# A change to a kernel

A Trainium2 kernel in Tile for eight cores. Each change is traced through the code before it is run; then its result is given, and at the end why.

## The reference

~~~python
import numpy as np
import jax
import jax.numpy as jnp
def _softmax(x, axis=-1):
    return jax.nn.softmax(x, axis=axis)
def _gelu(x):
    return jax.nn.gelu(x, approximate=True)
def _silu(x):
    return jax.nn.silu(x)
def _sigmoid(x):
    return jax.nn.sigmoid(x)
def _layernorm(x, axis=-1, eps=1e-05):
    m = jnp.mean(x, axis=axis, keepdims=True)
    v = jnp.var(x, axis=axis, keepdims=True)
    return (x - m) / jnp.sqrt(v + eps)
def _scatter_add(tgt, idx, src, axis=0):
    return tgt.at[idx].add(src)
def _segment_sum(src, seg, n):
    return jax.ops.segment_sum(src, seg, n)
kernel_name = 'mk_prb_d1_jaxref_r4_38bd3c'
def setup_float32(seed: int=0):
    np.random.seed(seed)
    _w = jnp.asarray
    def _L0_attn_setup():
        import jax, jax.numpy as jnp
        import numpy as np
        K_FACTOR = 0.5
        key = jax.random.key(0)
        k1, k2, k3, k4 = jax.random.split(key, 4)
        B, S, H, I = (1, 512, 1024, 2752)
        x = jax.random.normal(k1, (B, S, H), dtype=jnp.float32)
        w_gate = jax.random.normal(k2, (I, H), dtype=jnp.float32) * 0.02
        w_up = jax.random.normal(k3, (I, H), dtype=jnp.float32) * 0.02
        w_down = jax.random.normal(k4, (H, I), dtype=jnp.float32) * 0.02
        return {'x': x, 'w_gate': w_gate, 'w_up': w_up, 'w_down': w_down}
    _L0_attn_in = _L0_attn_setup()
    def _L0_ffn_setup():
        import jax, jax.numpy as jnp
        import numpy as np
        HID, INT, LAT, NE, K = (1024, 2048, 512, 8, 2)
        LN_EPS = 1e-05
        def _layernorm(x, gamma, beta):
            mu = jnp.mean(x, axis=-1, keepdims=True)
            var = jnp.var(x, axis=-1, keepdims=True)
            return (x - mu) * jax.lax.rsqrt(var + LN_EPS) * gamma + beta
        key = jax.random.key(0)
        ks = jax.random.split(key, 8)
        s = lambda d: 1.0 / np.sqrt(d)
        return {'hidden_states': jax.random.normal(ks[0], (4, 512, HID), jnp.float32), 'gate_w': jax.random.normal(ks[1], (HID, NE), jnp.float32) * s(HID), 'up_w': jax.random.normal(ks[2], (HID, INT), jnp.float32) * s(HID), 'down_w': jax.random.normal(ks[3], (INT, HID), jnp.float32) * s(INT), 'fc1_w': jax.random.normal(ks[4], (HID, LAT), jnp.float32) * s(HID), 'fc2_w': jax.random.normal(ks[5], (LAT, HID), jnp.float32) * s(LAT), 'expert_w': jax.random.normal(ks[6], (LAT, LAT), jnp.float32), 'ln_gamma': jnp.ones((HID,), jnp.float32), 'ln_beta': jnp.zeros((HID,), jnp.float32)}
    _L0_ffn_in = _L0_ffn_setup()
    _d = {'L0_attn_x': _L0_attn_in['x'], 'L0_attn_w_gate': _L0_attn_in['w_gate'], 'L0_attn_w_up': _L0_attn_in['w_up'], 'L0_attn_w_down': _L0_attn_in['w_down'], 'L0_ffn_gate_w': _L0_ffn_in['gate_w'], 'L0_ffn_up_w': _L0_ffn_in['up_w'], 'L0_ffn_down_w': _L0_ffn_in['down_w'], 'L0_ffn_fc1_w': _L0_ffn_in['fc1_w'], 'L0_ffn_fc2_w': _L0_ffn_in['fc2_w'], 'L0_ffn_expert_w': _L0_ffn_in['expert_w'], 'L0_ffn_ln_gamma': _L0_ffn_in['ln_gamma'], 'L0_ffn_ln_beta': _L0_ffn_in['ln_beta']}
    _x0 = _d['L0_attn_x']
    _d['L0_attn_x'] = jax.random.normal(jax.random.fold_in(jax.random.key(0), 1), (4, 512, 1024), dtype=_x0.dtype)
    del _x0
    return _d
def reference_float32(L0_attn_x, L0_attn_w_gate, L0_attn_w_up, L0_attn_w_down, L0_ffn_gate_w, L0_ffn_up_w, L0_ffn_down_w, L0_ffn_fc1_w, L0_ffn_fc2_w, L0_ffn_expert_w, L0_ffn_ln_gamma, L0_ffn_ln_beta):
    def _L0_attn_ref(x, w_gate, w_up, w_down):
        import jax, jax.numpy as jnp
        import numpy as np
        K_FACTOR = 0.5
        s = jax.nn.silu(jnp.einsum('bsh,ih->bsi', x, w_gate))
        B, S, I = s.shape
        k = int(K_FACTOR * I)
        _, idx = jax.lax.top_k(-jnp.abs(s), k)
        flat = s.reshape(B * S, I)
        rows = jnp.arange(B * S)[:, None]
        flat = flat.at[rows, idx.reshape(B * S, k)].set(0.0)
        s = flat.reshape(B, S, I)
        s = s * jnp.einsum('bsh,ih->bsi', x, w_up)
        return jnp.einsum('bsi,hi->bsh', s, w_down)
    def _L0_ffn_ref(hidden_states, gate_w, up_w, down_w, fc1_w, fc2_w, expert_w, ln_gamma, ln_beta):
        import jax, jax.numpy as jnp
        import numpy as np
        HID, INT, LAT, NE, K = (1024, 2048, 512, 8, 2)
        LN_EPS = 1e-05
        def _layernorm(x, gamma, beta):
            mu = jnp.mean(x, axis=-1, keepdims=True)
            var = jnp.var(x, axis=-1, keepdims=True)
            return (x - mu) * jax.lax.rsqrt(var + LN_EPS) * gamma + beta
        logits = jnp.einsum('bsh,he->bse', hidden_states, gate_w)
        routing_weights, selected_experts = jax.lax.top_k(logits, K)
        h = jax.nn.relu(jnp.einsum('bsh,hi->bsi', hidden_states, up_w)) ** 2
        shared_out = jnp.einsum('bsi,ih->bsh', h, down_w)
        x_latent = jnp.einsum('bsh,hl->bsl', hidden_states, fc1_w)
        expert_out = jnp.einsum('bsl,lm->bsm', x_latent, expert_w)
        moe_out = expert_out * jnp.sum(routing_weights, axis=-1, keepdims=True)
        routed_out = jnp.einsum('bsl,lh->bsh', moe_out, fc2_w)
        return _layernorm(shared_out + routed_out, ln_gamma, ln_beta)
    x = L0_attn_x
    xn = _layernorm(x, axis=-1)
    x = x + _L0_attn_ref(xn, L0_attn_w_gate, L0_attn_w_up, L0_attn_w_down) + _L0_ffn_ref(xn, L0_ffn_gate_w, L0_ffn_up_w, L0_ffn_down_w, L0_ffn_fc1_w, L0_ffn_fc2_w, L0_ffn_expert_w, L0_ffn_ln_gamma, L0_ffn_ln_beta)
    return x
_drawn_inputs = setup_float32
def setup_float32(seed=0):
    import zlib
    import numpy as np
    out = dict(_drawn_inputs(seed))
    spreads = {'L0_ffn_ln_gamma': (1.0, 0.2), 'L0_ffn_ln_beta': (0.0, 0.1)}
    factors = {}
    for name, (base, spread) in spreads.items():
        noise = np.random.default_rng([zlib.crc32(name.encode()), seed]).standard_normal(out[name].shape)
        drawn = base * np.exp(spread * noise) if base else spread * noise
        out[name] = jnp.asarray(drawn.astype(out[name].dtype))
    for name, factor in factors.items():
        out[name] = (out[name] * factor).astype(out[name].dtype)
    return out
def setup_inputs():
    return {k: jnp.asarray(v).astype(jnp.bfloat16) for k, v in setup_float32(0).items()}
def reference(**inputs):
    out = reference_float32(**{k: v.astype(jnp.float32) for k, v in inputs.items()})
    return jax.tree.map(lambda v: v.astype(jnp.bfloat16), out)
~~~

## The kernel

This version passes the check below.

~~~python
from concourse import mybir
import concourse.bass as bass
from concourse.libnrt import PhysicalAddress, get_dma_mask_from_physical, logical_to_physical_core_id
AF = mybir.ActivationFunctionType
ALU = mybir.AluOpType
BF = mybir.dt.bfloat16
F32 = mybir.dt.float32
I16 = mybir.dt.int16
KB = 1024
I_DIM = 2752
NCH = 22
KEEP0 = 1376
FIRST, SECOND = 1, 0
PARTS = (
    (FIRST, 0, 512),
    (FIRST, 512, 512),
    (SECOND, 0, 256),
    (SECOND, 256, 256),
    (SECOND, 512, 128),
    (SECOND, 640, 128),
    (SECOND, 768, 128),
)
HALVES = (slice(0, 64), slice(64, 128))
ALL = slice(0, 128)
STORES = (
    (FIRST, 0, 256, ALL),
    (FIRST, 256, 256, ALL),
    (FIRST, 512, 512, ALL),
    (SECOND, 0, 256, ALL),
    (SECOND, 256, 256, ALL),
    (SECOND, 512, 256, ALL),
    (SECOND, 768, 256, HALVES[0]),
    (SECOND, 768, 256, HALVES[1]),
)
NCHUNKS = [(0, 256), (256, 256), (512, 512), (1024, 512), (1536, 512), (2048, 512), (2560, 192)]
GP = [(0, 256), (256, 256), (512, 512), (1024, 512), (1536, 512), (2048, 512), (2560, 192)]
DP = [(0, 8), (8, 15), (15, 22)]
UP = [(2560, 192), (0, 256), (256, 512), (768, 512), (1280, 512), (1792, 512), (2304, 256)]
NWARM = 18
GROUPS = [list(range(8))]
def input_shard_spec():
    a8 = ("core_a", "core_b", "hbm")
    return {
        "L0_attn_x": (("core_a", "core_b"), "hbm", None),
        "L0_attn_w_gate": (None, a8),
        "L0_attn_w_up": (None, a8),
        "L0_attn_w_down": (a8, None),
        "L0_ffn_fc1_w": (a8, None),
    }
def kernel(tc, ins, outs):
    nc = tc.nc
    x_d = ins["L0_attn_x"][0, :, :].rearrange("(t p) h -> p t h", p=128)
    with tc.sbuf_pool(name="arena", bufs=1) as ar, tc.sbuf_pool(name="small", bufs=1) as sm, tc.psum_pool(
        name="mm", bufs=8
    ) as pm, tc.manual_schedule():
        gT = ar.tile([128, 8, I_DIM + 8], BF, name="gT", offset=0)
        dT = ar.tile([128, 8, NCH, 128], BF, name="dT", offset=0)
        uT = ar.tile([128, 8, I_DIM], BF, name="uT", offset=44 * KB)
        fin = ar.tile([128, 2, 8, 1024], BF, name="fin", offset=44 * KB)
        y = ar.tile([128, 2, 1024], F32, name="y", offset=76 * KB)
        upw = ar.tile([128, 8, 2048], BF, name="upw", offset=88 * KB)
        dnw = [ar.tile([128, 4, 1024], BF, name="dnw%d" % i, offset=(88 + 8 * i) * KB) for i in range(4)]
        fold = ar.tile([128, 8, 512], BF, name="fold", offset=56 * KB)
        fold_r = ar.tile([128, 512], BF, name="fold_r", offset=64 * KB)
        fc2 = ar.tile([128, 4, 1024], BF, name="fc2", offset=48 * KB)
        sfd = ar.tile([128, 2 * NCH + 7, 128], BF, name="sfd", offset=128 * KB)
        SO = (0, NCH + 1)
        sT = [sfd[:, o : o + NCH, :] for o in SO]
        f_T = sfd[:, 2 * NCH + 1 : 2 * NCH + 5, :]
        S0 = 128 * KB + 256 * (2 * NCH + 7)
        W5 = 5632
        AB = 2 * I_DIM
        s_s = ar.tile([128, NCH * 128 + 128], BF, name="s0", offset=S0)
        s_f = ar.tile([128, NCH * 128 + 768], BF, name="s1", offset=S0 + W5 + 256)
        s_t = [s_s, s_f]
        u_x = [s_s[:, 2816:2944], s_f[:, 3456:3584]]
        rl = ar.tile([128, 2, 512], BF, name="rl", offset=S0 + W5 + 256)
        S0 += 256 + 1536
        ab = [ar.tile([128, I_DIM], BF, name="ab%d" % t, offset=S0 + 2 * W5 + t * AB) for t in range(2)]
        pT = ar.tile([128, NCH, 256], BF, name="pT", offset=S0 + 2 * W5 + 2 * AB)
        junk = [ar.tile([128, I_DIM], BF, name="junk%d" % t, offset=S0 + 4 * W5 + (2 + t) * AB) for t in range(2)]
        gam = ar.tile([128, 1024], BF, name="gam", offset=124 * KB)
        bet = ar.tile([128, 1024], BF, name="bet", offset=126 * KB)
        rows = ar.tile([128, 2, 1024], BF, name="rows", offset=84 * KB)
        g_T = ar.tile([128, I_DIM], BF, name="g_T", offset=S0 + 4 * W5 + 3 * AB)
        u_T = ar.tile([128, I_DIM], BF, name="u_T", offset=S0 + 4 * W5 + 4 * AB)
        d_T = ar.tile([128, NCH, 128], BF, name="d_T", offset=S0 + 4 * W5 + 4 * AB)
        R0 = S0 + 5 * W5 + 4 * AB
        xT = ar.tile([128, 8, 256], BF, name="xT", offset=R0)
        hT = ar.tile([128, 16, 256], BF, name="hT", offset=R0 + 4 * KB)
        exw = ar.tile([128, 4, 512], BF, name="exw", offset=116 * KB)
        eo = ar.tile([128, 4, 256], BF, name="eo", offset=84 * KB)
        x1 = ar.tile([128, 2, 1024], BF, name="x1", offset=120 * KB)
        xj = ar.tile([128, 4, 512], BF, name="xj", offset=S0 + 2 * W5)
        xr = ar.tile([128, 8, 258], BF, name="xr", offset=S0 + 2 * W5 + AB)
        P0 = S0 + 2 * W5 + 2 * AB
        muB = ar.tile([128, 256], F32, name="muB", offset=P0)
        dhi = ar.tile([128, 2, 128], BF, name="dhi", offset=P0 + KB)
        dlo = ar.tile([128, 2, 128], BF, name="dlo", offset=P0 + KB + 512)
        z = [ar.tile([128, 256], F32, name="z%d" % b, offset=P0 + (2 + b) * KB) for b in range(2)]
        idn = sm.tile([128, 128], BF, name="idn")
        ones = sm.tile([128, 128], BF, name="ones")
        G0 = S0 + 4 * W5 + 2 * AB
        diag = ar.tile([128, 128], BF, name="diag", offset=G0)
        thrB = [ar.tile([128, 128], BF, name="thrB%d" % t, offset=G0 + 256 * (t + 1)) for t in range(2)]
        mhalf = sm.tile([128, 1], F32, name="mhalf")
        st = sm.tile([128, 2, 2, 6], F32, name="st")
        mv = sm.tile([128, 2, 2], F32, name="mv")
        rstd = sm.tile([128, 2], F32, name="rstd")
        mean = sm.tile([128, 2, 2], F32, name="mean")
        mu = sm.tile([128, 2], F32, name="mu")
        ncs = sm.tile([128, 4], F32, name="ncs")
        rs = sm.tile([128, 2], F32, name="rs")
        rs2 = sm.tile([128, 2], F32, name="rs2")
        lg = sm.tile([128, 2, 8], F32, name="lg")
        t8 = sm.tile([128, 2, 8], F32, name="t8")
        rw = sm.tile([128, 2], F32, name="rw")
        cand = sm.tile([128, 1], F32, name="cand")
        cnt = sm.tile([128, 1], F32, name="cnt")
        okb = sm.tile([128, 1], F32, name="okb")
        nb = sm.tile([128, 1], F32, name="nb")
        asum = sm.tile([128, 1], F32, name="asum")
        q = sm.tile([128, 1], F32, name="q")
        scr = sm.tile([128, 16], BF, name="scr")
        thr = [sm.tile([128, 1], I16, name="thr%d" % t) for t in range(2)]
        def after(first, load):
            tc.add_manual_dep(
                load.ins,
                first.ins.name,
                mybir.DependencyInfo(mybir.DependencyClass.Sync, mybir.DependencyReason.DATA),
                reason="behind the exchange",
            )
        upw_d = ins["L0_ffn_up_w"][:, :].rearrange("(c p) f -> p c f", p=128)
        def upw_load(lo, n, c=0, cn=8):
            return nc.sync.dma_start(out=upw[:, c : c + cn, lo : lo + n], in_=upw_d[:, c : c + cn, lo : lo + n])
        for t in range(2):
            for h in range(2):
                nc.sync.dma_start(out=x1[:, t, 512 * h : 512 * h + 512], in_=x_d[:, t, 512 * h : 512 * h + 512])
        for c in range(0, 8, 2):
            upw_load(0, 256, c, 2)
        upw_load(256, 256, 0, 4)
        upw_load(256, 256, 4, 4)
        for i, n in enumerate(("L0_ffn_ln_gamma", "L0_ffn_ln_beta")):
            nc.sync.dma_start(out=rows[0:1, i, :], in_=ins[n][None, :])
        upw_load(512, 256, 0, 4)
        upw_load(512, 256, 4, 4)
        upw_load(768, 256)
        upw_load(1024, 256)
        upw_load(1280, 256, 0, 4)
        nc.sync.dma_start_transpose(out=g_T[:, None, :], in_=ins["L0_attn_w_gate"][:, :])
        upw_load(1280, 256, 4, 4)
        upw_load(1536, 256, 0, 4)
        upw_load(1536, 256, 4, 4)
        upw_load(1792, 256, 0, 4)
        def mm_tile():
            return pm.tile([128, 512], F32, name="mmp")
        def tr_tile():
            return pm.tile([128, 8, 128], BF, name="mmp")
        nc.gpsimd.memset(ones[:], 1.0)
        nc.gpsimd.memset(idn[:], 0.0)
        nc.gpsimd.affine_select(
            out=idn[:], in_=idn[:], pattern=[[-1, 128]], compare_op=ALU.not_equal, fill=1.0, base=0, channel_multiplier=1
        )
        nc.gpsimd.memset(mhalf[:], -0.5)
        nc.vector.memset(xr[:, :, 256:257], -1.0)
        nc.vector.memset(cand[:], 16384.0)
        nc.vector.memset(nb[:], 0.5 - 16384.0)
        def bn(src, t, c):
            nc.vector.bn_stats(out=st[:, t, c, :], in_=src[:, t, 512 * c : 512 * c + 512])
        def ln_scale(t, dst):
            r = dst[:, t : t + 1]
            nc.vector.bn_aggr(out=mv[:, t, :], in_=st[:, t, :, :])
            nc.gpsimd.tensor_scalar(out=r, in0=mv[:, t, 1:2], scalar1=1e-5, scalar2=None, op0=ALU.add)
            nc.gpsimd.tensor_tensor(out=r, in0=r, in1=mhalf[:], op=ALU.pow)
        def ln_norm(dst, src, t, lo=0, hi=1024, op1=ALU.mult):
            nc.vector.tensor_scalar(
                out=dst[:, t, lo:hi],
                in0=src[:, t, lo:hi],
                scalar1=mv[:, t, 0:1],
                scalar2=rstd[:, t : t + 1],
                op0=ALU.subtract,
                op1=op1,
            )
        warm = mm_tile()
        for i in range(NWARM):
            nc.tensor.matmul(warm[:, 0:128], lhsT=ones[:], rhs=ones[:], start=(i == 0), stop=(i == NWARM - 1))
        def x_sum(t, h):
            sl = slice(512 * h, 512 * h + 512)
            nc.vector.tensor_scalar(
                out=xj[:, 2 * t + h, :],
                in0=x1[:, t, sl],
                scalar1=1.0 / 1024,
                scalar2=None,
                op0=ALU.mult,
                op1=ALU.add,
                accum_out=mean[:, t, h : h + 1],
            )
        def x_transpose(t, c, n):
            tp = tr_tile()
            for k in range(n):
                h = 128 * (c + k)
                nc.tensor.transpose(tp[:, k, :], x1[:, t, h : h + 128], idn[:])
            return tp
        tps = {}
        for t, h in ((0, 0), (0, 1), (1, 0)):
            x_sum(t, h)
        for t, c, n in ((0, 0, 4), (0, 4, 4), (1, 0, 2), (1, 2, 2), (1, 4, 4)):
            tps[t, c] = x_transpose(t, c, n)
        for t, c, n in ((0, 0, 4), (1, 0, 2), (1, 2, 2), (0, 4, 4), (1, 4, 4)):
            ev = nc.vector.tensor_copy if (t, c) == (1, 0) else nc.scalar.copy
            ev(out=xr[:, c : c + n, 128 * t : 128 * t + 128], in_=tps[t, c][:, 0:n, :])
        x_sum(1, 1)
        nc.vector.tensor_tensor(out=mu[:], in0=mean[:, :, 0], in1=mean[:, :, 1], op=ALU.add)
        for t in range(2):
            nc.vector.tensor_scalar(
                out=dhi[:, t, :], in0=idn[:], scalar1=mu[:, t : t + 1], scalar2=None, op0=ALU.mult
            )
        for t in range(2):
            nc.vector.scalar_tensor_tensor(
                out=dlo[:, t, :], in0=idn[:], scalar=mu[:, t : t + 1], in1=dhi[:, t, :], op0=ALU.mult, op1=ALU.subtract
            )
        def x_var(t):
            bn(x1, t, 0)
            bn(x1, t, 1)
            ln_scale(t, rs)
        x_var(0)
        def raw_mm(ps, i, cs):
            for c in cs:
                nc.tensor.matmul(
                    ps[:, 0:257],
                    lhsT=upw[:, c, 128 * i : 128 * i + 128],
                    rhs=xr[:, c, 0:257],
                    start=(c == 0),
                    stop=(c == 7),
                )
        early = [mm_tile() for i in range(4)]
        for c in (0, 2):
            for i in range(2):
                raw_mm(early[i], i, range(c, c + 2))
        ps = mm_tile()
        for t in range(2):
            for k, d in enumerate((dhi, dlo)):
                nc.tensor.matmul(
                    ps[:, 128 * t : 128 * t + 128], lhsT=ones[:], rhs=d[:, t, :], start=(k == 0), stop=(k == 1)
                )
        nc.scalar.copy(out=muB[:], in_=ps[:, 0:256])
        for c in (4, 6):
            for i in range(2):
                raw_mm(early[i], i, range(c, c + 2))
        for cs in (range(4), range(4, 8)):
            for i in range(2, 4):
                raw_mm(early[i], i, cs)
        for c in range(0, 8, 2):
            nc.vector.tensor_tensor(
                out=xT[:, c : c + 2, :],
                in0=xr[:, c : c + 2, 0:256],
                in1=muB[:, None, :].to_broadcast([128, 2, 256]),
                op=ALU.subtract,
            )
        x_var(1)
        nc.gpsimd.tensor_tensor(out=rs2[:], in0=rs[:], in1=rs[:], op=ALU.mult)
        for i, ps in enumerate(early):
            nc.scalar.copy(out=ncs[:, i : i + 1], in_=ps[:, 256:257])
            nc.vector.scalar_tensor_tensor(
                out=z[i % 2][:], in0=muB[:], scalar=ncs[:, i : i + 1], in1=ps[:, 0:256], op0=ALU.mult, op1=ALU.add
            )
            nc.vector.scalar_tensor_tensor(
                out=hT[:, i, :], in0=z[i % 2][:], scalar=0.0, in1=z[i % 2][:], op0=ALU.max, op1=ALU.mult
            )
        def gcast(cc, k, dst, src, o, n):
            inc = cc.remote_dma_broadcast_einops(
                dst[:, :, o : o + n], src[:, o : o + n], remote_sem=cc.sems[k], repeat="R p f -> S p R f"
            )
            cc.wait_inc(cc.sems[k], inc, acquire=[dst[:, :, o : o + n]])
        with tc.collective(replica_groups=GROUPS, shared_outs=[gT[:, :, 0:I_DIM]], sems=len(GP)) as cc:
            for i, (o, n) in enumerate(GP):
                gcast(cc, i, gT, g_T, o, n)
        nc.gpsimd.partition_broadcast(gam[:], rows[0:1, 0, :])
        nc.gpsimd.partition_broadcast(bet[:], rows[0:1, 1, :])
        g_in = nc.gpsimd.tensor_copy(out=scr[:, 0:11], in_=gT[:, 0, 0:I_DIM:256])
        def up_mm(ps, j, b, lo, n, cs=range(8), at=None):
            at = 256 * b if at is None else at
            i = 2 * j + b
            for c in cs:
                m = nc.tensor.matmul(
                    ps[:, at + lo : at + lo + n],
                    lhsT=upw[:, c, 128 * i : 128 * i + 128],
                    rhs=xT[:, c, lo : lo + n],
                    start=(c == 0),
                    stop=(c == 7),
                )
            return m
        def up_out(ps, j):
            a = nc.scalar.activation(out=rl[:, j % 2, :], in_=ps[:], func=AF.Relu)
            nc.vector.tensor_tensor(
                out=hT[:, 2 * j : 2 * j + 2, :].rearrange("p a b -> p (a b)"), in0=ps[:], in1=rl[:, j % 2, :], op=ALU.mult
            )
            return a
        def up_split(j):
            split = [mm_tile() for b in range(2)]
            for cs in (range(4), range(4, 8)):
                for b in range(2):
                    m = up_mm(split[b], j, b, 0, 256, cs, 0)
                if (j, cs[0]) == (5, 0):
                    after(m, upw_load(1792, 256, 4, 4))
            for b, ps in enumerate(split):
                r = rl[:, j % 2, 256 * b : 256 * b + 256]
                nc.scalar.activation(out=r, in_=ps[:, 0:256], func=AF.Relu)
                nc.vector.tensor_tensor(out=hT[:, 2 * j + b, :], in0=ps[:, 0:256], in1=r, op=ALU.mult)
        up_split(2)
        for j in range(3, 5):
            ps = mm_tile()
            for b in range(2):
                up_mm(ps, j, b, 0, 256)
            up_out(ps, j)
        for j in range(5, 8):
            up_split(j)
        def proj(t, w, o, n):
            ps = mm_tile()
            for c in range(8):
                nc.tensor.matmul(
                    ps[:, 0:n],
                    lhsT=xT[:, c, 128 * t : 128 * t + 128],
                    rhs=w[:, c, o : o + n],
                    start=(c == 0),
                    stop=(c == 7),
                )
            return ps
        def gate(t, k):
            o, n = NCHUNKS[k]
            ps = proj(t, gT, o, n if n > 192 else 200)
            if n == 192:
                nc.vector.tensor_copy(out=lg[:, t, :], in_=ps[:, 192:200])
            for lo, m, at in ((0, n, o),) if n > 192 else ((0, 192, o), (128, 64, o + 192)):
                a = nc.scalar.activation(out=s_t[t][:, at : at + m], in_=ps[:, lo : lo + m], func=AF.Silu, scale=rs[:, t : t + 1])
            nc.vector.tensor_scalar(
                out=ab[t][:, o : o + n].bitcast(I16),
                in0=s_t[t][:, o : o + n].bitcast(I16),
                scalar1=0x7FFF,
                scalar2=None,
                op0=ALU.bitwise_and,
            )
            return a
        def d_search(t):
            bit = 16384
            while bit >= 1:
                nc.vector.tensor_scalar(
                    out=junk[0][:].bitcast(I16),
                    in0=ab[t][:].bitcast(I16),
                    scalar1=cand[:],
                    scalar2=None,
                    op0=ALU.is_lt,
                    op1=ALU.add,
                    accum_out=cnt[:],
                )
                nc.vector.tensor_scalar(
                    out=okb[:], in0=cnt[:], scalar1=float(KEEP0), scalar2=float(bit), op0=ALU.is_le, op1=ALU.mult
                )
                last = bit == 1
                nc.vector.scalar_tensor_tensor(
                    out=thr[t][:] if last else cand[:],
                    in0=okb[:],
                    scalar=-1.0 if last else -bit / 2.0,
                    in1=cand[:],
                    op0=ALU.add,
                    op1=ALU.add,
                )
                bit //= 2
                yield
        def a_search(t):
            bit = 16384
            while bit >= 1:
                nc.scalar.activation(
                    out=junk[1][:], in_=ab[t][:].bitcast(I16), func=AF.Sign, bias=nb[:], scale=1.0, accum_out=asum[:]
                )
                nc.scalar.activation(out=q[:], in_=asum[:], func=AF.Sign, bias=1.0, scale=1.0)
                if bit > 1:
                    nc.scalar.activation(out=nb[:], in_=q[:], func=AF.Identity, bias=nb[:], scale=-bit / 2.0)
                bit //= 2
                yield
        ds, as_ = d_search(FIRST), a_search(SECOND)
        def dstep(n=1):
            for _ in range(n):
                next(ds, None)
        def astep(n=1):
            for _ in range(n):
                next(as_, None)
        for k in range(3):
            sent = gate(SECOND, k)
            gate(FIRST, k)
        after(
            sent,
            nc.sync.dma_start(
                out=gT[:, :, I_DIM : I_DIM + 8], in_=ins["L0_ffn_gate_w"][:, :].rearrange("(c p) f -> p c f", p=128)
            ),
        )
        nc.sync.dma_start(out=s_f[:, 2816:3328], in_=ins["L0_ffn_fc1_w"][:, :])
        for at in (3328, 3392):
            nc.sync.dma_start(out=s_f[:, at : at + 64], in_=ins["L0_attn_w_down"][:, 2688:2752])
        for k in range(3, 7):
            gate(SECOND, k)
        astep()
        gate(FIRST, 3)
        astep()
        gate(FIRST, 4)
        gate(FIRST, 5)
        gate(FIRST, 6)
        def after_u(load):
            after(u_in, load)
        dnw_d = ins["L0_ffn_down_w"][:, :].rearrange("(c p) f -> p c f", p=128)
        def dnw_load(i, lo=0, hi=4):
            return nc.sync.dma_start(out=dnw[i][:, lo:hi, :], in_=dnw_d[:, 4 * i + lo : 4 * i + hi, :])
        after(sent, dnw_load(0, 0, 2))
        after(g_in, nc.sync.dma_start_transpose(out=u_T[:, None, :], in_=ins["L0_attn_w_up"][:, :]))
        dnw_load(0, 2, 4)
        with tc.collective(replica_groups=GROUPS, shared_outs=[uT[:]], sems=len(UP)) as cc:
            for i, (o, n) in enumerate(UP):
                gcast(cc, i, uT, u_T, o, n)
        u_in = nc.gpsimd.tensor_copy(out=scr[:, 0:6], in_=uT[:, 0, 200:I_DIM:500])
        def u_rows(ps, i, at):
            for c in range(8):
                nc.tensor.matmul(
                    ps[:, at : at + 256],
                    lhsT=uT[:, c, 128 * i : 128 * i + 128],
                    rhs=xT[:, c, :],
                    start=(c == 0),
                    stop=(c == 7),
                )
        for jj in range(-1, 10):
            ps = mm_tile()
            if jj < 0:
                for t in range(2):
                    for c in range(8):
                        nc.tensor.matmul(
                            ps[:, 256 + 64 * t : 320 + 64 * t],
                            lhsT=xT[:, c, 128 * t : 128 * t + 128],
                            rhs=uT[:, c, 2688:2752],
                            start=(c == 0),
                            stop=(c == 7),
                        )
                u_rows(ps, 20, 0)
                for t in range(2):
                    for at in (0, 64):
                        nc.scalar.copy(out=u_x[t][:, at : at + 64], in_=ps[:, 256 + 64 * t : 320 + 64 * t])
                ev = nc.scalar.copy(out=pT[:, 20, :], in_=ps[:, 0:256])
                exw_d = ins["L0_ffn_expert_w"][:, :].rearrange("(c p) f -> p c f", p=128)
                after(ev, nc.sync.dma_start(out=exw[:], in_=exw_d))
            else:
                u_rows(ps, 2 * jj, 0)
                u_rows(ps, 2 * jj + 1, 256)
                ev = nc.scalar.copy(out=pT[:, 2 * jj : 2 * jj + 2, :].rearrange("p a b -> p (a b)"), in_=ps[:])
                if jj == 2:
                    after(ev, dnw_load(1, 0, 2))
                    dnw_load(1, 2, 4)
                    after_u(nc.sync.dma_start_transpose(out=sfd[:, NCH + 1 :, :], in_=s_f[:]))
                    after_u(nc.sync.dma_start_transpose(out=d_T[:, 0:21, :], in_=ins["L0_attn_w_down"][:, 0:2688]))
                    after_u(nc.sync.dma_start_transpose(out=sfd[:, 0 : NCH + 1, :], in_=s_s[:]))
                    nc.gpsimd.tensor_copy(out=d_T[:, 21, :], in_=sfd[:, 2 * NCH + 5, :])
                    for t, c in ((FIRST, 2 * NCH + 6), (SECOND, NCH)):
                        nc.gpsimd.tensor_copy(out=pT[:, 21, 128 * t : 128 * t + 128], in_=sfd[:, c, :])
                    dnw_load(2, 0, 2)
                    dnw_load(2, 2, 4)
            if jj % 2:
                astep()
        ps = mm_tile()
        for k in range(4):
            nc.tensor.matmul(ps[:], lhsT=f_T[:, k, :], rhs=exw[:, k, :], start=(k == 0), stop=(k == 3))
        fold_out = nc.scalar.copy(out=fold_r[:], in_=ps[:])
        with tc.collective(replica_groups=GROUPS, shared_outs=[dT[:], fold[:]], sems=len(DP) + 1) as cc:
            inc = cc.remote_dma_broadcast_einops(
                fold[:], fold_r[:], remote_sem=cc.sems[len(DP)], repeat="R p f -> S p R f"
            )
            cc.wait_inc(cc.sems[len(DP)], inc, acquire=[fold[:]])
            def latent(src, w, dst, kk, j):
                ps = mm_tile()
                for b in range(2):
                    m = 2 * j + b
                    for c in range(kk):
                        nc.tensor.matmul(
                            ps[:, 256 * b : 256 * b + 256],
                            lhsT=w[:, c, 128 * m : 128 * m + 128],
                            rhs=src[:, c, :],
                            start=(c == 0),
                            stop=(c == kk - 1),
                        )
                nc.vector.tensor_copy(out=dst[:, 2 * j : 2 * j + 2, :].rearrange("p a b -> p (a b)"), in_=ps[:])
            astep()
            dstep(15)
            def on_diag(t):
                nc.vector.tensor_tensor(
                    out=diag[:], in0=idn[:], in1=thr[t][:].bitcast(BF).to_broadcast([128, 128]), op=ALU.mult
                )
            on_diag(FIRST)
            for t in range(2):
                nc.vector.max(out=t8[:, t, :], in_=lg[:, t, :])
                nc.vector.tensor_scalar(
                    out=rw[:, t : t + 1],
                    in0=t8[:, t, 0:1],
                    scalar1=t8[:, t, 1:2],
                    scalar2=rs2[:, t : t + 1],
                    op0=ALU.add,
                    op1=ALU.mult,
                )
            def ffn_down(pss, t, c0, c1):
                for c in range(c0, c1):
                    for hh in range(2):
                        m = nc.tensor.matmul(
                            pss[hh][:],
                            lhsT=hT[:, c, 128 * t : 128 * t + 128],
                            rhs=dnw[c // 4][:, c % 4, 512 * hh : 512 * hh + 512],
                            start=(c == 0),
                            stop=(c == 15),
                        )
                return m
            def shared_out(pss, t):
                for hh in range(2):
                    o = y[:, t, 512 * hh : 512 * hh + 512]
                    r = rs2[:, t : t + 1]
                    if t == FIRST:
                        nc.scalar.activation(out=o, in_=pss[hh][:], func=AF.Identity, scale=r)
                    else:
                        nc.vector.tensor_scalar(out=o, in0=pss[hh][:], scalar1=r, scalar2=None, op0=ALU.mult)
            def routed(t):
                for hh in range(2):
                    ps = mm_tile()
                    for c in range(4):
                        nc.tensor.matmul(
                            ps[:],
                            lhsT=eo[:, c, 128 * t : 128 * t + 128],
                            rhs=fc2[:, c, 512 * hh : 512 * hh + 512],
                            start=(c == 0),
                            stop=(c == 3),
                        )
                    sl = slice(512 * hh, 512 * hh + 512)
                    nc.vector.scalar_tensor_tensor(
                        out=y[:, t, sl], in0=ps[:], scalar=rw[:, t : t + 1], in1=y[:, t, sl], op0=ALU.mult, op1=ALU.add
                    )
            def signed(t):
                nc.vector.tensor_tensor(
                    out=pT[:, :, 128 * t : 128 * t + 128],
                    in0=pT[:, :, 128 * t : 128 * t + 128],
                    in1=sT[t],
                    op=ALU.mult,
                )
                sb = sT[t].bitcast(I16)
                nc.vector.tensor_scalar(out=sb, in0=sb, scalar1=0x7FFF, scalar2=None, op0=ALU.bitwise_and)
            def spread(t):
                ps = mm_tile()
                nc.tensor.matmul(ps[:, 0:128], lhsT=ones[:], rhs=diag[:], start=True, stop=True)
                return ps
            def mask(t, ps):
                nc.vector.tensor_copy(out=thrB[t][:], in_=ps[:, 0:128])
                for lo, hi in ((0, 6), (6, 14), (14, 22)) if t == FIRST else ((14, 22), (0, 6), (6, 14)):
                    if lo != 0:
                        yield
                    m = sT[t][:, lo:hi, :]
                    p = pT[:, lo:hi, 128 * t : 128 * t + 128]
                    nc.vector.tensor_tensor(
                        out=m, in0=m, in1=thrB[t][:, None, :].to_broadcast([128, hi - lo, 128]), op=ALU.is_ge
                    )
                    nc.vector.tensor_tensor(out=p, in0=p, in1=m, op=ALU.mult)
            def ln_in(t):
                bn(y, t, 0)
                bn(y, t, 1)
                ln_scale(t, rstd)
            def ln_out(t):
                nc.gpsimd.tensor_tensor(out=y[:, t, :], in0=y[:, t, :], in1=gam[:], op=ALU.mult)
                nc.gpsimd.tensor_tensor(out=y[:, t, :], in0=y[:, t, :], in1=x1[:, t, :], op=ALU.add)
            def ln_all(t):
                for a, b, op0, op1 in (
                    (mv[:, t, 0:1], gam[:], ALU.subtract, ALU.mult),
                    (rstd[:, t : t + 1], x1[:, t, :], ALU.mult, ALU.add),
                ):
                    nc.vector.scalar_tensor_tensor(
                        out=y[:, t, :], in0=y[:, t, :], scalar=a, in1=b, op0=op0, op1=op1
                    )
            signed(FIRST)
            def d_piece(i, first):
                lo, hi = DP[i]
                inc = cc.remote_dma_broadcast_einops(
                    dT[:, :, lo:hi, :].rearrange("p r c f -> p r (c f)"),
                    d_T[:, lo:hi, :].rearrange("p c f -> p (c f)"),
                    remote_sem=cc.sems[i],
                    repeat="R p f -> S p R f",
                )
                after(first, cc.last_trigger)
                cc.wait_inc(cc.sems[i], inc, acquire=[dT[:, :, lo:hi, :]])
            astep(3)
            sh = [[mm_tile() for hh in range(2)] for t in range(2)]
            m = ffn_down(sh[FIRST], FIRST, 0, 8)
            after(m, dnw_load(3))
            m = ffn_down(sh[SECOND], SECOND, 0, 8)
            fc2_d = ins["L0_ffn_fc2_w"][:, :].rearrange("(c p) f -> p c f", p=128)
            after(m, nc.sync.dma_start(out=fc2[:], in_=fc2_d))
            m = ffn_down(sh[FIRST], FIRST, 8, 12)
            d_piece(0, m)
            m = ffn_down(sh[FIRST], FIRST, 12, 16)
            for i in range(1, len(DP)):
                d_piece(i, m)
            for t in range(2):
                nc.gpsimd.tensor_tensor(out=x1[:, t, :], in0=bet[:], in1=x1[:, t, :], op=ALU.add)
            tps = spread(FIRST)
            signed(SECOND)
            masks = mask(FIRST, tps)
            next(masks)
            shared_out(sh[FIRST], FIRST)
            ffn_down(sh[SECOND], SECOND, 8, 12)
            latent(xT, fold, eo, 8, 0)
            next(masks)
            latent(xT, fold, eo, 8, 1)
            next(masks, None)
            ffn_down(sh[SECOND], SECOND, 12, 16)
            shared_out(sh[SECOND], SECOND)
            astep(15)
        routed(FIRST)
        ln_in(FIRST)
        routed(SECOND)
        nc.vector.scalar_tensor_tensor(
            out=thr[SECOND][:], in0=q[:], scalar=0.5, in1=nb[:], op0=ALU.mult, op1=ALU.subtract
        )
        on_diag(SECOND)
        ln_norm(y, y, FIRST)
        ln_out(FIRST)
        ln_in(SECOND)
        o_d = outs[0].rearrange("a b h -> (a b) h").rearrange("(r t p) h -> p t r h", t=2, p=128)
        def down(i, ps, c, rows=slice(0, 128), start=False, stop=False):
            t, lo, n = PARTS[i]
            nc.tensor.matmul(
                ps[:, 0:n],
                lhsT=pT[rows, c, 128 * t : 128 * t + 128],
                rhs=dT[rows, lo // 128 : -(-(lo + n) // 128), c, lo % 128 : lo % 128 + min(n, 128)],
                start=start,
                stop=stop,
            )
        def down_half(ps, c, h, rows=slice(0, 128), start=False, stop=False):
            for g in HALVES:
                nc.tensor.matmul(
                    ps[g, 0:64],
                    lhsT=pT[rows, c, 128 * SECOND + h.start : 128 * SECOND + h.stop],
                    rhs=dT[rows, 7, c, g],
                    start=start,
                    stop=stop,
                )
        sends = []
        def final(o, rows, t, sl, ps, k):
            nc.vector.scalar_tensor_tensor(
                out=fin[rows, t, 0, sl], in0=ps, scalar=rs[rows, t : t + 1], in1=y[rows, t, sl], op0=ALU.mult, op1=ALU.add
            )
            if o is not None:
                sends.append((t, o, rows, k))
        def down_out(i, ps):
            t, lo, n = PARTS[i]
            for at in range(0, n, 256):
                m = min(n, 256)
                sl = slice(lo + at, lo + at + m)
                k = next(k for k, p in enumerate(STORES) if p[0] == t and p[1] <= sl.start < p[1] + p[2])
                final(sl, ALL, t, sl, ps[:, at : at + m], k)
        def half_out(ps, h, k):
            for g in HALVES:
                o = slice(896, 1024) if g.start else None
                final(o, h, SECOND, slice(896 + g.start, 896 + g.stop), ps[g, 0:64], k)
        with tc.collective(replica_groups=GROUPS, shared_outs=[fin[:, :, 1:8, :]], sems=len(STORES)) as cc:
            acc = [mm_tile() for i in range(2)]
            for c in range(14):
                for i in range(2):
                    if (c, i) == (6, 0):
                        tps = spread(SECOND)
                        for _ in mask(SECOND, tps):
                            pass
                    down(i, acc[i], c, start=c == 0)
            acc += [mm_tile() for i in range(2, len(PARTS))]
            for i, ps in enumerate(acc):
                half = 64 * (i % 2)
                down(i, ps, 21, slice(half, half + 64), start=i > 1)
            for i in range(2):
                for c in range(14, 21):
                    down(i, acc[i], c, stop=c == 20)
            for i in range(2):
                down_out(i, acc[i])
            ln_all(SECOND)
            for i in range(2, len(PARTS)):
                for c in range(21):
                    down(i, acc[i], c, stop=c == 20)
                down_out(i, acc[i])
            tails = [mm_tile() for h in HALVES]
            for h, ps in zip(HALVES, tails):
                down_half(ps, 21, h, h, start=True)
            for k, (h, ps) in enumerate(zip(HALVES, tails)):
                for c in range(21):
                    down_half(ps, c, h, stop=c == 20)
                half_out(ps, h, 6 + k)
            for arm in tc.SwitchCoreId([mybir.EngineType.Pool, mybir.EngineType.SP], n=512):
                rank = arm.logical % 8
                first = arm.logical - rank
                phys = [logical_to_physical_core_id(first + r, arm.node_id_4, trn_type="TRN2") for r in range(8)]
                masks = [get_dma_mask_from_physical(p, phys[0]) for p in phys]
                if rank == 0:
                    cc.wait_entry_barrier(synchronizes=[fin[:, :, 1:8, :]])
                to = PhysicalAddress.from_phys(phys[0])
                for k, (t, lo, n, rows) in enumerate(STORES):
                    if rank == 0:
                        sl = slice(lo, lo + n)
                        mine = [p for p in sends if p[3] == k]
                        cc.wait_inc(
                            cc.sems[k],
                            len(mine) * sum(m.bit_count() for m in masks[1:]),
                            acquire=[fin[p[2], t, 1:8, p[1]] for p in mine],
                        )
                        nc.sync.dma_start(out=o_d[rows, t, :, sl], in_=fin[rows, t, :, sl])
                for t, sl, rows, k in sends:
                    if rank != 0:
                        cc.remote_dma(
                            fin[rows, t, rank, sl],
                            fin[rows, t, 0, sl],
                            remote_sem=cc.sems[k],
                            pid=to.pnc,
                            routing_id=to.rid,
                            dma_engine_mask=masks[rank],
                        )
~~~

## The check

Each version is built for the chip and then run in the instruction-level simulator with its race detector on. The run must end, and the outputs must be finite and agree with the reference within bounds. A version can fail by a data race, a semaphore race, a deadlock, NaN or inf, wrong values, a read of memory that it has not written, or a refusal by the build. The simulator fills memory that was never written with NaN and refuses most reads of bytes that still belong to an earlier tile. Tile gives a tile its slot at its first write; tiles of one tag take their slots in the order in which the code first writes them, while other ready work may be reordered; a deadlock over slots is found when the kernel is built.

## Change 1, to the kernel above

~~~diff
--- before.py
+++ after.py
@@ -49,7 +49,7 @@
     }
 def kernel(tc, ins, outs):
     nc = tc.nc
-    x_d = ins["L0_attn_x"][0, :, :].rearrange("(t p) h -> p t h", p=128)
+    x_r = ins["L0_attn_x"][0, :, :].rearrange("(q t g) h -> t g q h", t=2, g=2)
     with tc.sbuf_pool(name="arena", bufs=1) as ar, tc.sbuf_pool(name="small", bufs=1) as sm, tc.psum_pool(
         name="mm", bufs=8
     ) as pm, tc.manual_schedule():
@@ -135,7 +135,7 @@
             return nc.sync.dma_start(out=upw[:, c : c + cn, lo : lo + n], in_=upw_d[:, c : c + cn, lo : lo + n])
         for t in range(2):
             for h in range(2):
-                nc.sync.dma_start(out=x1[:, t, 512 * h : 512 * h + 512], in_=x_d[:, t, 512 * h : 512 * h + 512])
+                nc.sync.dma_start(out=x1[:, t, 512 * h : 512 * h + 512], in_=x_r[t, :, :, 512 * h : 512 * h + 512])
         for c in range(0, 8, 2):
             upw_load(0, 256, c, 2)
         upw_load(256, 256, 0, 4)
~~~

### Trace

1. Hunk 1 replaces `x_d`, a view of this core's x rows as `(t p) h -> p t h`, by `x_r`, `(q t g) h -> t g q h` with t=2, g=2. Hunk 2 changes the four loads into `x1[:, t, 512*h : 512*h+512]`, which now read `x_r[t, :, :, 512*h : 512*h+512]`. Only `x1` contents and the source access pattern are touched. Slots, banks, semaphores and tags are unchanged.

2. Shapes. The shard spec splits dim 0 of (4, 512, 1024) four ways and dim 1 two ways, so `ins["L0_attn_x"][0, :, :]` is 256 × 1024. With t=2 and g=2, q is 64. The source of one load is [2, 64, 512] and the destination is [128, 512]. Both hold 65,536 elements, but the ranks differ. Is the operand legal? The leading source dims (g stride 1 row, q stride 4 rows) do not merge into one step, so the source stays three-dimensional. That is a DRAM side, where the Trainium skill's SBUF page puts no partition rule. The SBUF side still steps partitions in dim 0 only. Whether the builder takes unequal ranks with equal element counts is not shown in the printed lines, so a refusal remains possible.

3. Which rows land where, if the DMA is accepted. Elements pair in order, so partition p = 64g + q receives row 4q + 2t + g. First trip t=0, h=0: p=0 gets row 0, p=1 gets row 4, p=63 gets row 252, p=64 gets row 1, p=127 gets row 253. Trip t=1: p=0 gets row 2, p=1 gets row 6, p=127 gets row 255. All 256 rows occur once, and h=0 and h=1 agree on them. Every byte of `x1` is written, so no unwritten read follows. Before the change, t=0, p=1 held row 1 and t=1, p=0 held row 128.

4. Does the middle of the kernel care about row order? `x_sum`, `bn`, `x_transpose`, `gate`, both searches, `ffn_down` and `routed` treat each (t, p) as an independent token. `x_transpose` puts token (t, p) at column 128t + p of `xr`, and `down` takes `pT[rows, c, 128*t : 128*t+128]` back to output partition p. The residual uses `x1[:, t, :]` at the same place. The values are therefore right for the token held there, and they keep the permutation through to `fin`.

5. Does the exit undo the permutation? `final` writes `fin[rows, t, 0, sl]`. A nonzero rank sends it to `fin[rows, t, rank, sl]` at the same partitions. Rank 0 stores `out=o_d[rows, t, :, sl], in_=fin[rows, t, :, sl]`. `o_d` is `(r t p) h -> p t r h` with t=2, p=128, so it places the token at row 256r + 128t + p. That line is untouched. For r=0, t=0, p=1, output row 1 carries the result for input row 4. For t=1, p=0, output row 128 carries the result for row 2. For t=1, p=127, row 255 carries row 255, which is right by coincidence. The suspicion stands: only a few rows stay in place.

6. Could the split tail compensate? `half_out` uses `HALVES` of 64 partitions, the same size as g. Its `rows` go to `o_d[rows, ...]` with the identical mapping, so p=64 still goes to row 64 or 192. It stores by partition half and does not interleave rows by g.

7. Weights and collectives. `input_shard_spec` and the gathers of gate, up, down and fold do not use x's row order. `gT`, `uT` and `dT` are unchanged, and nothing else reads `x_d`, so no name is left undefined.

8. Ordering. The same four destinations are loaded on `nc.sync` before the same readers, and Tile tracks these tile accesses. The sources are disjoint reads of an input. The innermost run is 512 contiguous bf16 values, and descriptors stay far below the 65,535 per engine that the Trainium skill's DMA page gives. No race or hang arises.

9. Weighing. The certain fault, once the kernel builds, is that loads use row 4q+2t+g while stores use row 128t+p. Rows are independent random tokens, so output row 1 holding token 4 differs from the reference by far more than rounding. Values remain finite. The one competing outcome, met earlier, is a refusal of [2, 64, 512] against [128, 512]. The forecast is wrong values.

Verdict before the run: it gives wrong values (chance of passing: 3 in 100).

### Result

The version gave wrong values.

~~~text
AssertionError: relative error 1.400158e+00 > 2e-2
assert 1.4001575254772272 < 0.02
~~~

## Trying a fix

Step 5 found the fault: `x_r` loads row 4q + 2t + g, while `o_d` stores at 128t + p. The relative error 1.400158 against 2e-2 fits rows of independent tokens exchanged. The store view needs the same split, applied per partition half, because p = 64g + q.

~~~diff
--- before.py
+++ after.py
@@ -623,5 +623,5 @@
         ln_out(FIRST)
         ln_in(SECOND)
-        o_d = outs[0].rearrange("a b h -> (a b) h").rearrange("(r t p) h -> p t r h", t=2, p=128)
+        o_d = outs[0].rearrange("a b h -> (a b) h").rearrange("(r q t g) h -> g q t r h", q=64, t=2, g=2)
         def down(i, ps, c, rows=slice(0, 128), start=False, stop=False):
             t, lo, n = PARTS[i]
@@ -707,5 +707,7 @@
                             acquire=[fin[p[2], t, 1:8, p[1]] for p in mine],
                         )
-                        nc.sync.dma_start(out=o_d[rows, t, :, sl], in_=fin[rows, t, :, sl])
+                        for g, part in enumerate(HALVES):
+                            if rows in (ALL, part):
+                                nc.sync.dma_start(out=o_d[g, :, t, :, sl], in_=fin[part, t, :, sl])
                 for t, sl, rows, k in sends:
                     if rank != 0:
~~~

Partition 64g + q now returns to row 256r + 4q + 2t + g, the row its token came from, and both sides of each store are [64, 8, n]. Rank 0 issues 14 stores in place of 8: six whole ones split in two, two halves kept. Each half still reads inside the bytes its `cc.wait_inc` acquires, so the order holds. The remaining risk is the larger number of DMAs inside one arm. A pass is expected. Chance of passing: 92 in 100.

The patched version passed the check.

The run confirms one row order for loads and stores. The fault is cured and the regrouped loads stay; six stores become two each. The patched version was not run on a chip. "Each half still reads inside the bytes its `cc.wait_inc` acquires" is false: slot 0 of `fin` is rank 0's own write, and the last store's columns 768 to 895 are acquired by the wait for k = 6. The order holds all the same: a later read waits for every count that acquires its bytes, and Tile orders the read of slot 0 behind the local write.

## Why change 1 failed

A load and a store that name rows by a partition formula have to use the same formula, when, as here, a token that leaves `x1` at (t, p) reaches `fin` at the same (t, p). Before the change `x_d` and `o_d` both split the 256 rows as `(t p)`, and that agreement alone protected the output. The rule comes from the two access patterns and not from the simulator: a chip that runs them as written would also return permuted rows for the failing version (not run).

The trace in hindsight. The forecast was right. Steps 3 and 5 decided it, and their rows hold when recounted. "Only a few rows stay in place" is exactly four of 256: 4q + 2t + g = 128t + 64g + q leaves rows 0, 85, 170 and 255. Step 2 left open whether the builder takes a [2, 64, 512] source for a [128, 512] destination. The failing run reached the comparison, so it was accepted, and the patched version, which keeps these loads and passes, bears out the pairing p = 64g + q of step 3. Step 6 is wrong in one detail that did not matter: g has size 2, and it is the block of one g that spans 64 partitions.

To carry over. When a change regroups the rows of an input load, write the row that each partition holds as a formula, follow any move of the rows in between, and compare it with the formula of the output view. One sampled partition that disagrees shows the fault, but a few that agree prove nothing: rows 0, 85, 170 and 255 agree here.
